# A change to a kernel

A Trainium2 kernel in Tile for eight cores. Each change is traced through the code before it is run; then its result is given, and at the end why.

## The inputs

From the reference program:

~~~python
kernel_name = 'mk_adj_ffn_d1_adj_r2_e5c3f9'
~~~

The reference program's inputs, by name, type and shape, before any split over the cores:

~~~text
x: bfloat16 [2048, 512]
adj: bfloat16 [2048, 2048]
L0_gnn_W_seq: bfloat16 [512, 512]
L0_gnn_a1: bfloat16 [32]
L0_gnn_a2: bfloat16 [32]
L0_gnn_W_out: bfloat16 [512, 512]
L0_gnn_b_out: bfloat16 [512]
L0_ffn_router_w: bfloat16 [512, 8]
L0_ffn_w1: bfloat16 [8, 512, 2048]
L0_ffn_w2: bfloat16 [8, 2048, 512]
~~~

## The kernel

This version passes the check below.

~~~python
import numpy as np
import ml_dtypes
import concourse.bass as bass
from concourse import mybir
A = mybir.AluOpType
AF = mybir.ActivationFunctionType
AX = mybir.AxisListType
BF = mybir.dt.bfloat16
F32 = mybir.dt.float32
F16 = mybir.dt.float16
I32 = mybir.dt.int32
G8 = [list(range(8))]
R8 = ("core_a", "core_b", "hbm")
SAFE = 40.0
H, DH, D, N, F, E, C = 16, 32, 512, 2048, 2048, 8, 256
NA = 6
ND = 6
NP = 4
NB = ND + NP
PW = 33
VO, WO, NO, DO = 0, H * PW, H * PW + 2 * NB, H * PW + 2 * NB + 2 * NA
MW = DO + NA * PW
def input_shard_spec():
    return {
        "x": (R8, None),
        "adj": (R8, None),
        "L0_ffn_w1": (R8, None, None),
        "L0_ffn_w2": (R8, None, None),
    }
def _consts():
    p = np.arange(128)
    ident = np.eye(128)
    bmask = np.zeros((128, 4, 2, H))
    for c in range(4):
        for q in range(4):
            bmask[32 * q : 32 * q + 32, c, :, 4 * c + q] = 1.0
    tri_incl = (p[:, None] <= p[None, :]).astype(np.float64)
    tri_str = (p[:, None] < p[None, :]).astype(np.float64)
    ones = np.ones((128, 128))
    iota = np.tile(np.arange(128)[None, :], (128, 1))
    tok = np.zeros((128, 16, 2))
    for k in range(16):
        r, t = divmod(k, 2)
        tok[:, k, 0] = r * 256 - 4096
        tok[:, k, 1] = 2 * p + t
    t1 = np.concatenate([ident, bmask.reshape(128, 128), np.tile(np.eye(32), (4, 1))], axis=1)
    t2 = np.concatenate([tri_incl, tri_str, ones, iota, iota + 1, tok.reshape(128, 32)], axis=1)
    esel = np.zeros((16, 16, 128))
    for h in range(16):
        esel[h, h, :] = 1.0
    bf = ml_dtypes.bfloat16
    return t1.astype(bf), t2.astype(bf), esel.reshape(16, 2048).astype(bf)
def kernel(tc, ins, outs):
    nc = tc.nc
    V, S, P, T = nc.vector, nc.scalar, nc.gpsimd, nc.tensor
    x, adj, out = ins["x"], ins["adj"], outs[0]
    t1_np, t2_np, esel_np = _consts()
    t1_d = nc.inline_tensor(t1_np, name="ctable1")
    t2_d = nc.inline_tensor(t2_np, name="ctable2")
    esel_d = nc.inline_tensor(esel_np, name="cesel")
    RW = D + 4
    x1n_all_d = nc.dram_tensor("x1n_all", [N, RW // 2], F32)
    with (
        tc.sbuf_pool(name="main", bufs=1) as sb,
        tc.sbuf_pool(name="work", bufs=2) as wk,
        tc.psum_pool(name="psJ", bufs=1) as pj,
    ):
        at_cm = tc.sbuf_pool(name="att", bufs=1)
        at = at_cm.__enter__()
        xs = sb.tile([128, 2, D], BF, name="xs")
        nc.sync.dma_start(out=xs[:], in_=x[:, :].rearrange("(p t) f -> p t f", t=2))
        ct1 = sb.tile([128, 288], BF, name="ct1")
        nc.sync.dma_start(out=ct1[:], in_=t1_d[:, :])
        ident = ct1[:, 0:128]
        bmask = ct1[:, 128:256].rearrange("p (c w h) -> p c w h", c=4, w=2)
        mod32 = ct1[:, 256:288]
        wseq = [at.tile([128, D], BF, name=f"wseq{k}") for k in range(4)]
        for k in range(4):
            nc.sync.dma_start(out=wseq[k][:], in_=ins["L0_gnn_W_seq"][k * 128 : (k + 1) * 128, :])
        avec = at.tile([128, 2, DH], BF, name="avec")
        for w, nm in enumerate(("L0_gnn_a1", "L0_gnn_a2")):
            nc.sync.dma_start(out=avec[:, w], in_=ins[nm][:].partition_broadcast(128))
        adjn = [at.tile([128, N], BF, name=f"adjn{t}") for t in range(2)]
        for t in range(2):
            nc.sync.dma_start(out=adjn[t][:], in_=adj[:, :].rearrange("(p t) j -> p t j", t=2)[:, t])
        esel = at.tile([16, 16, 128], BF, name="esel")
        nc.sync.dma_start(out=esel[:], in_=esel_d[:, :].rearrange("k (h p) -> k h p", h=16))
        ct2 = sb.tile([128, 672], BF, name="ct2")
        nc.sync.dma_start(out=ct2[:], in_=t2_d[:, :])
        tri_i, tri_s, ones = ct2[:, 0:128], ct2[:, 128:256], ct2[:, 256:384]
        iota, iota1, tokc = ct2[:, 384:512], ct2[:, 512:640], ct2[:, 640:672]
        rw = sb.tile([128, 4, E + 1], BF, name="rw")
        nc.sync.dma_start(out=rw[:, :, 0:E], in_=ins["L0_ffn_router_w"][:, :].rearrange("(k p) e -> p k e", p=128))
        bout = sb.tile([1, D], BF, name="bout")
        nc.sync.dma_start(out=bout[:], in_=ins["L0_gnn_b_out"][:].unsqueeze(0))
        mine = [at.tile([128, MW // 2], F32, name=f"mine{t}") for t in range(2)]
        every = [at.tile([128, 8, MW // 2], F32, name=f"every{t}") for t in range(2)]
        def send(cc, sem, out_ap, in_ap, repeat=None, rearrange=None):
            inc = cc.remote_dma_broadcast_einops(out_ap, in_ap, remote_sem=sem, repeat=repeat, rearrange=rearrange)
            trigger = cc.last_trigger
            cc.wait_inc(sem, inc, acquire=[out_ap])
            return trigger
        def group(outs_, stream):
            return tc.collective(replica_groups=G8, shared_outs=outs_, sems=len(outs_), stream=stream)
        def after(later, earlier):
            tc.add_manual_dep(later.ins, earlier.ins.name, mybir.DependencyInfo(
                mybir.DependencyClass.NoSync, mybir.DependencyReason.SCHED_ONLY), reason="issue order on one engine")
        def order(*ops):
            for later, earlier in zip(ops[1:], ops):
                after(later, earlier)
        P.memset(rw[:, :, E : E + 1], 1.0)
        wz = sb.tile([128, 256], BF, name="wz")
        P.memset(wz[:], 0.0)
        spare = pj.tile([128, 512], F32, name="spare")
        def warm(n, rhs, behind=None, lhs=None):
            lhs = wz[:, 0:128] if lhs is None else lhs
            for _ in range(n):
                op = T.matmul(spare[0 : lhs.shape[-1], 256 : 256 + rhs.shape[-1]], lhs, rhs, start=True, stop=True)
                if behind is not None:
                    after(op, behind)
            return op
        warm(16, wz[:])
        dummy = sb.tile([128, 1], F32, name="dummy")
        V.memset(dummy[:], 0.0)
        S.activation(dummy[:], dummy[:], AF.Exp)
        mhalf = sb.tile([128, 1], F32, name="mhalf")
        V.memset(mhalf[:], -0.5)
        def row_stats(src, mv, rs, t, marks=None):
            st = wk.tile([128, 6], F32, name="bnst")
            V.bn_stats(st[:], src)
            V.bn_aggr(mv[:, t], st[:])
            op = V.tensor_scalar(mv[:, t, 1:2], mv[:, t, 1:2], 1e-5, None, A.add)
            if marks is not None:
                marks.append(op)
            P.tensor_tensor(rs[:, t : t + 1], mv[:, t, 1:2], mhalf[:], A.pow)
        mv1 = sb.tile([128, 2, 2], F32, name="mv1")
        rs1 = sb.tile([128, 2], F32, name="rs1")
        score = at.tile([128, 2, 2 * H], F32, name="score")
        sclip = at.tile([128, 2, 2 * H], F32, name="sclip")
        s2m = at.tile([128, 2, H + 1], F32, name="s2m")
        s2all = at.tile([128, 8, 2, H + 1], F32, name="s2all")
        xc = at.tile([128, 2, D], BF, name="xc")
        for t in range(2):
            row_stats(xs[:, t], mv1, rs1, t)
            V.tensor_scalar(xc[:, t], xs[:, t], mv1[:, t, 0:1], None, A.subtract)
        acf = at.tile([128, 2], F32, name="acf")
        bd = at.tile([128, 4, 2, H], BF, name="bd")
        asel = at.tile([128, 2, DH], F32, name="asel")
        V.tensor_tensor(asel[:], avec[:], mod32.unsqueeze(1).broadcast_to([128, 2, DH]), A.mult)
        V.tensor_reduce(acf[:], asel[:], AX.X, A.add)
        for w in range(2):
            V.tensor_scalar(bd[:, :, w], bmask[:, :, w], acf[:, w : w + 1], None, A.mult)
        wT = at.tile([128, 4, 4, 128], BF, name="wT")
        wa = at.tile([128, 4, 2 * H], BF, name="wa")
        u = at.tile([128, 2, H], BF, name="u")
        brs = at.tile([128, 2, H], F32, name="brs")
        winv = at.tile([128, 2, NA], F32, name="winv")
        xcT = at.tile([128, 4, 256], BF, name="xcT")
        uT = at.tile([16, 256], BF, name="uT")
        diag = at.tile([128, 2, NA, 128], BF, name="diag")
        U = at.tile([128, NB, 256], BF, name="U")
        adjT = at.tile([128, 16, 256], BF, name="adjT")
        ident16 = sb.tile([128, 128], F16, name="ident16")
        P.tensor_copy(ident16[:], ident)
        ncr = sb.tile([128, E], F32, name="ncr")
        with tc.psum_pool(name="psA", bufs=3) as pa:
            for t in range(2):
                pt = pa.tile([128, 4, 128], BF, name="ptA")
                for k in range(4):
                    T.transpose(pt[:, k], xc[:, t, k * 128 : (k + 1) * 128], ident)
                V.tensor_copy(xcT[:, :, t * 128 : (t + 1) * 128], pt[:])
            pwa = pa.tile([128, 4, 2 * H], F32, name="psm", bufs=2)
            for k in range(4):
                pt = pa.tile([128, 4, 128], BF, name="ptA")
                for c in range(4):
                    T.transpose(pt[:, c], wseq[k][:, c * 128 : (c + 1) * 128], ident)
                S.copy(wT[:, k], pt[:])
                for c in range(4):
                    T.matmul(pwa[:, k], wT[:, k, c], bd[:, c].rearrange("p w h -> p (w h)"), start=(c == 0), stop=(c == 3))
            deg = sb.tile([128, 2], F32, name="deg")
            iso = sb.tile([128, 2], F32, name="iso")
            junk2 = at.tile([128, N], BF, name="junk2", bufs=1)
            junk = at.tile([128, N], BF, name="junk", bufs=1)
            deg0_op = V.tensor_scalar(junk[:], adjn[0][:], 1.0, 0.0, A.mult, A.add, accum_out=deg[:, 0:1])
            deg1_op = S.activation(junk2[:], adjn[1][:], AF.Copy, accum_out=deg[:, 1:2])
            fixes = []
            for t in range(2):
                V.tensor_scalar(iso[:, t : t + 1], deg[:, t : t + 1], 0.0, None, A.is_equal)
                fixes.append(V.tensor_scalar(adjn[t][:], adjn[t][:], iso[:, t : t + 1], None, A.max))
            wa_copy = V.tensor_copy(wa[:], pwa[:])
            after(wa_copy, deg0_op)
            last_v = []
            ag_cm = group([e[:] for e in every], "values")
            ag = ag_cm.__enter__()
            for t in range(2):
                psc = pa.tile([128, 2 * H], F32, name="psm", bufs=2)
                pseq = pa.tile([128, D], F32, name="pseq", bufs=2)
                for k in range(4):
                    psc_op = T.matmul(psc[:], xcT[:, k, t * 128 : (t + 1) * 128], wa[:, k], start=(k == 0), stop=(k == 3))
                for k in range(4):
                    seq_op = T.matmul(pseq[:], xcT[:, k, t * 128 : (t + 1) * 128], wseq[k][:], start=(k == 0), stop=(k == 3))
                m = mine[t][:].bitcast(BF)
                vv = m[:, VO : VO + H * PW].rearrange("p (h c) -> p h c", c=PW)
                V.tensor_scalar(score[:, t], psc[:], rs1[:, t : t + 1], None, A.mult)
                V.tensor_scalar(sclip[:, t], score[:, t], SAFE, -SAFE, A.min, A.max)
                S.activation(vv[:, :, DH], sclip[:, t, H : 2 * H], AF.Exp)
                S.activation(winv[:, t], sclip[:, t, H : H + NA], AF.Exp, scale=-0.8)
                S.activation(m[:, WO:NO].rearrange("p (h two) -> p h two", two=2),
                             sclip[:, t, H + NA :].unsqueeze(2).broadcast_to([128, NB, 2]), AF.Exp, scale=-0.8)
                u_op = S.activation(u[:, t], sclip[:, t, 0:H], AF.Exp, scale=0.8)
                V.tensor_scalar(brs[:, t], vv[:, :, DH], rs1[:, t : t + 1], None, A.mult)
                V.tensor_scalar(m[:, NO:DO].bitcast(F32), winv[:, t], -1.0, None, A.mult)
                V.tensor_tensor(vv[:, :, 0:DH], pseq[:].rearrange("p (h d) -> p h d", d=DH),
                                brs[:, t].unsqueeze(2).broadcast_to([128, H, DH]), A.mult)
                last_v.append(V.tensor_tensor(
                    m[:, DO:].rearrange("p (h c) -> p h c", c=PW), vv[:, 0:NA, :],
                    winv[:, t].unsqueeze(2).broadcast_to([128, NA, PW]), A.mult))
                send(ag, ag.sems[t], every[t][:], mine[t][:], repeat="R p f -> S p R f")
            ag_cm.__exit__(None, None, None)
            order(last_v[0], last_v[1], fixes[0], fixes[1])
            after(deg1_op, u_op)
            after(psc_op, seq_op)
            warm_op = warm(14, wz[:], psc_op)
            P.tensor_copy(s2m[:, :, 0:H], score[:, :, H:])
            sabs = at.tile([128, 2, 2 * H], F32, name="sabs")
            P.tensor_scalar(sabs[:], score[:], -1.0, None, A.mult)
            after(V.tensor_tensor(sabs[:], sabs[:], score[:], A.max), fixes[1])
            V.tensor_reduce(s2m[:, :, H], sabs[:], AX.X, A.max)
            with group([s2all[:].rearrange("p r t c -> p r (t c)")], "scores") as cc:
                send(cc, cc.sems[0], s2all[:].rearrange("p r t c -> p r (t c)"), s2m[:].rearrange("p t c -> p (t c)"),
                     repeat="R p f -> S p R f")
            put = pa.tile([16, 256], BF, name="psm", bufs=2)
            for t in range(2):
                after(T.transpose(put[:, t * 128 : (t + 1) * 128], u[:, t], ident), warm_op)
            uT_op = V.tensor_copy(uT[:], put[:])
            order(last_v[1], uT_op, fixes[0])
            P.tensor_tensor(diag[:], ident.unsqueeze(1).unsqueeze(1).broadcast_to([128, 2, NA, 128]),
                            u[:, :, 0:NA].unsqueeze(3).broadcast_to([128, 2, NA, 128]), A.mult)
            adjn_j = [a[:].rearrange("p (r q s) -> p r s q", r=8, s=2) for a in adjn]
            for kk in range(NB // 2):
                pu = pa.tile([128, 2, 256], F32, name="pseq", bufs=2)
                for q in range(2):
                    T.matmul(pu[:, q], esel[:, NA + 2 * kk + q, :], uT[:], start=True, stop=True)
                (V.tensor_copy if kk in (1, 3) else S.copy)(U[:, 2 * kk : 2 * kk + 2], pu[:])
                warm(2, wz[:])
            def transpose_adj(s, pool):
                for t in range(2):
                    for r0 in (0, 4):
                        if pool is None:
                            pt = spare[:, 0:256].bitcast(BF).rearrange("p (q f) -> p q f", q=4)
                        else:
                            pt = pool.tile([128, 4, 128], BF, name="ptA")[:]
                        for q in range(4):
                            T.transpose(pt[:, q], adjn_j[t][:, r0 + q, s], ident)
                        k0 = 8 * s + r0
                        (S.copy if t == 0 or s == 1 else V.tensor_copy)(adjT[:, k0 : k0 + 4, t * 128 : (t + 1) * 128], pt)
            transpose_adj(0, pa)
            transpose_adj(1, pa)
        smax = at.tile([128, 1], F32, name="smax")
        sflag = at.tile([128, 1], BF, name="sflag")
        flag = at.tile([1, 1], I32, name="flag")
        wout = sb.tile([128, 4, D], BF, name="wout")
        w1s = sb.tile([128, 4, F], BF, name="w1s")
        w2s = sb.tile([128, 16, D], BF, name="w2s")
        for w in (wout, w1s, w2s):
            P.tensor_copy(w[:, 0, 0:1], every[1][:, 7, 0:1].bitcast(BF)[:, 0:1])
        nc.sync.dma_start(out=wout[:], in_=ins["L0_gnn_W_out"][:, :].rearrange("(k p) f -> p k f", p=128))
        w1d = ins["L0_ffn_w1"][0].rearrange("(k p) f -> p k f", p=128)
        nc.sync.dma_start(out=w1s[:], in_=w1d)
        nc.sync.dma_start(out=w2s[:], in_=ins["L0_ffn_w2"][0].rearrange("(k p) f -> p k f", p=128))
        xsT = [sb.tile([128, 4, 128], BF, name=f"xsT{t}") for t in range(2)]
        hid = [sb.tile([128, D], F16, name=f"hid{t}") for t in range(2)]
        with tc.psum_pool(name="psX", bufs=3) as px, tc.psum_pool(name="psB", bufs=1) as pb:
            acc = [[pb.tile([128, 8, PW], F32, name=f"acc{t}{g}") for g in range(2)] for t in range(2)]
            for kk in range(16):
                s, r = divmod(kk, 8)
                first, last = kk == 0, kk == 15
                ev = every[s][:, r].bitcast(BF)
                vk = ev[:, VO : VO + H * PW].rearrange("p (h c) -> p h c", c=PW)
                w2k = ev[:, WO:NO].rearrange("p (h two) -> p h two", two=2)
                nwk = ev[:, NO:DO].bitcast(F32)
                wA = at.tile([128, NA, 256], BF, name="wA", bufs=3)
                wD = at.tile([128, ND, 256], BF, name="wD", bufs=5)
                wP = at.tile([128, NP, 256], BF, name="wP", bufs=5)
                for g in range(NA // 2):
                    xp = px.tile([128, 2, 256], F32, name="xp")
                    for t in range(2):
                        T.matmul(xp[:, :, t * 128 : (t + 1) * 128], adjn_j[t][:, r, s], diag[:, t, 2 * g : 2 * g + 2],
                                 start=True, stop=True)
                    for q in range(2):
                        h = 2 * g + q
                        S.activation(wA[:, h], xp[:, q], AF.Relu, bias=nwk[:, h : h + 1])
                for eng, w, h0, n in ((P, wP, ND, NP), (V, wD, 0, ND)):
                    V.tensor_tensor(
                        w[:].rearrange("p h (i two) -> p h i two", two=2),
                        U[:, h0 : h0 + n].rearrange("p h (i two) -> p h i two", two=2),
                        w2k[:, h0 : h0 + n].unsqueeze(2).broadcast_to([128, n, 128, 2]), A.max)
                    mask_op = eng.tensor_tensor(w[:], w[:], adjT[:, kk].unsqueeze(1).broadcast_to([128, n, 256]), A.mult)
                for t in range(2):
                    sl = slice(t * 128, (t + 1) * 128)
                    dn_op = T.matmul(acc[t][0][:, 0:NA], adjT[:, kk, sl], ev[:, DO:], start=first, stop=False)
                    if kk == 15:
                        after(dn_op, flag_loads[0])
                    for h in range(H):
                        w = wA[:, h] if h < NA else (wD[:, h - NA] if h < NA + ND else wP[:, h - NA - ND])
                        pv_op = T.matmul(acc[t][h // 8][:, h % 8], w[:, sl], vk[:, h],
                                 start=first and h == 8, stop=last and h % 8 == 7)
                if kk == 8:
                    flag_in = V.tensor_reduce(smax[:], s2all[:].rearrange("p r t c -> p (r t) c")[:, :, H], AX.X, A.max)
                    after(flag_in, mask_op)
                    V.tensor_scalar(sflag[:], smax[:], SAFE, None, A.is_gt)
                if kk == 10:
                    after(T.matmul(spare[0:1, 0:1], sflag[:], ones[:, 0:1], start=True, stop=True), pv_op)
                if kk == 12:
                    after(V.tensor_copy(flag[:], spare[0:1, 0:1]), mask_op)
                if kk == 13:
                    ET = mybir.EngineType
                    flag_loads, (unsafe,) = nc.values_load_multi_w_load_instructions(
                        flag[0:1, 0:1], engines=(ET.PE, ET.Pool, ET.Activation, ET.DVE, ET.SP), min_val=0, max_val=128)
                if kk in (4, 6):
                    t = (kk - 4) // 2
                    pt = spare[:, 0:256].bitcast(BF).rearrange("p (q f) -> p q f", q=4)
                    for q in range(4):
                        tr = T.transpose(pt[:, q], xs[:, t, q * 128 : (q + 1) * 128], ident)
                        if q == 0:
                            after(tr, pv_op)
                    S.copy(xsT[t][:], pt)
                if kk == 7:
                    for q in range(4):
                        tr = T.matmul(spare[:, 256 : 256 + E], ones, rw[:, q, 0:E], start=(q == 0), stop=(q == 3))
                        if q == 0:
                            after(tr, pv_op)
                if kk == 9:
                    after(V.tensor_scalar(ncr[:], spare[:, 256 : 256 + E], -1.0 / D, None, A.mult), mask_op)
                if kk == 14:
                    warm(8, wA[:, NA - 1], pv_op)
            with tc.If(unsafe > 0, preferred_fallthrough_block=False):
                s2_d = nc.dram_tensor("s2_row", [8, 128, 2], F32)
                with tc.sbuf_pool(name="fb", bufs=1) as fb:
                    for t in range(2):
                        for g in range(2):
                            V.memset(acc[t][g][:, :, DH], 1.0)
                    for g in range(2):
                        with tc.For_i(0, 8) as hh:
                            h = hh + 8 * g
                            s2h = fb.tile([128, 8, 2], F32, name="s2h")
                            V.tensor_copy(s2h[:].unsqueeze(3), s2all[:, :, :, bass.ds(h, 1)])
                            nc.sync.dma_start(out=s2_d[:, :, :].rearrange("r p s -> p r s"), in_=s2h[:])
                            s2b = fb.tile([128, N], F32, name="s2b")
                            nc.sync.dma_start(out=s2b[:], in_=s2_d[:, :, :].rearrange("r p s -> (r p s)").partition_broadcast(128))
                            vh = fb.tile([128, 2, 8, DH], BF, name="vh")
                            rb = fb.tile([128, 8], F32, name="rb")
                            for s in range(2):
                                ev = every[s][:].bitcast(BF)[:, :, bass.ds(h * PW, PW)]
                                V.reciprocal(rb[:], ev[:, :, DH])
                                V.tensor_tensor(vh[:, s], ev[:, :, 0:DH], rb[:].unsqueeze(2).broadcast_to([128, 8, DH]), A.mult)
                            for t in range(2):
                                sc = fb.tile([128, N], F32, name="sc")
                                lk = fb.tile([128, N], F32, name="lk")
                                pr = fb.tile([128, N], BF, name="pr")
                                prT = fb.tile([128, 16, 128], BF, name="prT")
                                mxr = fb.tile([128, 1], F32, name="mxr")
                                den = fb.tile([128, 1], F32, name="den")
                                V.tensor_scalar(sc[:], s2b[:], score[:, t, bass.ds(h, 1)], None, A.add)
                                V.scalar_tensor_tensor(lk[:], sc[:], 0.2, sc[:], A.mult, A.max)
                                V.tensor_scalar(sc[:], adjn[t][:], -1.0, 65500.0, A.add, A.mult)
                                V.tensor_tensor(lk[:], lk[:], sc[:], A.add)
                                V.tensor_reduce(mxr[:], lk[:], AX.X, A.max)
                                V.tensor_scalar(mxr[:], mxr[:], -1.0, None, A.mult)
                                S.activation(pr[:], lk[:], AF.Exp, bias=mxr[:], accum_out=den[:])
                                prj = pr[:].rearrange("p (r q s) -> p s r q", r=8, s=2)
                                for gg in range(4):
                                    ptp = px.tile([128, 2, 256], F32, name="xp")[:, 0].bitcast(BF).rearrange("p (q f) -> p q f", q=4)
                                    for q in range(4):
                                        T.transpose(ptp[:, q], prj[:, gg // 2, 4 * (gg % 2) + q], ident)
                                    V.tensor_copy(prT[:, 4 * gg : 4 * gg + 4], ptp)
                                pv = px.tile([128, 2, 256], F32, name="xp")[:, 0, 0:DH]
                                for k in range(16):
                                    T.matmul(pv, prT[:, k], vh[:, k // 8, k % 8], start=(k == 0), stop=(k == 15))
                                V.reciprocal(den[:], den[:])
                                V.tensor_scalar(acc[t][g][:, bass.ds(hh, 1), 0:DH], pv.unsqueeze(1), den[:], None, A.mult)
            for t in range(2):
                for g in range(2):
                    rec = wk.tile([128, 8], F32, name="rec")
                    V.reciprocal(rec[:], acc[t][g][:, :, DH])
                    V.tensor_tensor(hid[t][:, g * 256 : (g + 1) * 256].rearrange("p (h d) -> p h d", d=DH),
                                    acc[t][g][:, :, 0:DH], rec[:].unsqueeze(2).broadcast_to([128, 8, DH]), A.mult)
        at_cm.__exit__(None, None, None)
        po_cm = tc.sbuf_pool(name="post", bufs=1, reuse_waits="tile")
        po = po_cm.__enter__()
        lg = sb.tile([128, 2, E], F32, name="lg")
        x1b = [sb.tile([128, D], BF, name=f"x1b{t}") for t in range(2)]
        x1n = [sb.tile([128, RW // 2], F32, name=f"x1n{t}") for t in range(2)]
        mean2 = [w[:, D // 2 : D // 2 + 1] for w in x1n]
        rs2 = [w[:, D // 2 + 1 : D // 2 + 2] for w in x1n]
        x1all = [po.tile([128, 8, D], BF, name=f"x1all{t}") for t in range(2)]
        oh = sb.tile([128, E, 2], BF, name="oh")
        gt = sb.tile([128, E, 2], BF, name="gt")
        rt = sb.tile([128, 8, 2], BF, name="rt")
        gr = sb.tile([128, 8, 2], BF, name="gr")
        x1n_rows = x1n_all_d[:, :].rearrange("(R p t) f -> t p R f", R=8, t=2)
        with tc.psum_pool(name="psC", bufs=2, reuse_waits="tile") as pc:
            ag_cm = group([x1n_rows[0], rt[:], x1n_rows[1], x1all[0][:, :, 0:256]], "rows")
            ag = ag_cm.__enter__()
            ebs, pzs, hidTs = [], [], []
            for t in range(2):
                pz = pc.tile([128, D], F32, name="pz")
                pzs.append(pz)
                hidTs.append(wk.tile([128, 4, 128], F16, name="hidT"))
            def turn(t, behind):
                for q in range(2):
                    pt = pc.tile([128, 2, 128], F16, name="ptH", bufs=3)
                    for k in (2 * q, 2 * q + 1):
                        tr = T.transpose(pt[:, k % 2], hid[t][:, k * 128 : (k + 1) * 128], ident16[:])
                        after(tr, behind)
                        behind = tr
                    if t == 0:
                        S.copy(hidTs[t][:, 2 * q : 2 * q + 2], pt[:])
                    else:
                        V.tensor_copy(hidTs[t][:, 2 * q : 2 * q + 2], pt[:])
                return tr
            def bias(t, behind):
                op = T.matmul(pzs[t][:], ones[0:1, :], bout[:], start=True, stop=False)
                after(op, behind)
                return op
            def proj(t, ks, behind):
                for k in ks:
                    op = T.matmul(pzs[t][:], hidTs[t][:, k], wout[:, k], start=False, stop=(k == 3))
                    after(op, behind)
                return op
            op = proj(0, range(4), turn(0, bias(0, pv_op)))
            op = bias(1, turn(1, op))
            op = warm(5, wz[:], proj(1, range(4), op))
            pls = []
            for t in range(2):
                pl = pc.tile([128, E + 1], F32, name="pl")
                for k in range(4):
                    after(T.matmul(pl[:], xsT[t][:, k], rw[:, k], start=(k == 0), stop=False), op)
                pls.append(pl)
            elus, elu0 = [None], []
            for t in range(2):
                pz = pzs[t]
                ez = wk.tile([128, D], F32, name="ez")
                eb = wk.tile([128, D], F16, name="eb")
                lo, hi = slice(0, 256), slice(256, D)
                if t == 0:
                    V.tensor_scalar(ez[:, lo], pz[:, lo], 0.0, -1.0, A.min, A.mult)
                    S.activation(ez[:, hi], pz[:, hi], AF.Relu, scale=-1.0)
                    for h in (lo, hi):
                        S.activation(ez[:, h], ez[:, h], AF.Exp, scale=-1.0)
                    for h in (lo, hi):
                        elu0.append(V.scalar_tensor_tensor(eb[:, h], ez[:, h], -1.0, pz[:, h], A.add, A.max))
                else:
                    S.activation(ez[:], pz[:], AF.Relu, scale=-1.0)
                    S.activation(ez[:], ez[:], AF.Exp, scale=-1.0)
                    elus.append(V.scalar_tensor_tensor(eb[:], ez[:], -1.0, pz[:], A.add, A.max))
                ebs.append(eb)
            def stats(t):
                parts = [slice(0, 256), slice(256, D)] if t == 0 else [slice(0, D)]
                st = wk.tile([128, 2, 6], F32, name="bnst")
                ops = [V.tensor_tensor(x1b[t][:, h], ebs[t][:, h], xs[:, t, h], A.add) for h in parts]
                ops += [V.bn_stats(st[:, i], x1b[t][:, h]) for i, h in enumerate(parts)]
                ops += [
                    V.bn_aggr(x1n[t][:, D // 2 : RW // 2 ], st[:, 0 : len(parts)]),
                    V.tensor_scalar(rs2[t], rs2[t], 1e-5, None, A.add),
                ]
                P.tensor_tensor(rs2[t], rs2[t], mhalf[:], A.pow)
                return ops
            def normed(t):
                return V.tensor_scalar(x1n[t][:, 0 : D // 2].bitcast(BF), x1b[t][:], mean2[t], rs2[t], A.subtract, A.mult)
            def logits(t):
                pt2 = pc.tile([128, 4, 128], F16, name="ptH", bufs=3)
                for k in range(4):
                    T.transpose(pt2[:, k], ebs[t][:, k * 128 : (k + 1) * 128], ident16[:])
                ebT = wk.tile([128, 4, 128], F16, name="ebT")
                S.copy(ebT[:], pt2[:])
                for k in range(4):
                    T.matmul(pls[t][:], ebT[:, k], rw[:, k], start=False, stop=(k == 3))
                sums = sb.tile([128, 1], F32, name=f"sums{t}")
                return [
                    V.tensor_copy(sums[:], pls[t][:, E : E + 1]),
                    V.scalar_tensor_tensor(lg[:, t], ncr[:], sums[:], pls[t][:, 0:E], A.mult, A.add),
                ]
            st0, lg0, no0 = stats(0), logits(0), normed(0)
            inc3 = ag.remote_dma_broadcast_einops(x1all[0][:, :, 0:256], x1b[0][:, 0:256], remote_sem=ag.sems[3], repeat="R p f -> S p R f")
            inc0 = ag.remote_dma_broadcast_einops(x1n_rows[0], x1n[0][:], remote_sem=ag.sems[0], repeat="R p f -> S p R f")
            trig_t0 = ag.last_trigger
            lg1, st1 = logits(1), stats(1)
            order(*elu0, *st0, elus[1], no0, st1[0], st1[1], *lg0, st1[2], *lg1, st1[3])
            mx = sb.tile([128, 2], F32, name="mx")
            cand = sb.tile([128, 2, E], F32, name="cand")
            first_i = sb.tile([128, 2], F32, name="first_i")
            iob = iota[:, 0:E].unsqueeze(1).broadcast_to([128, 2, E])
            mx_op = V.tensor_reduce(mx[:], lg[:], AX.X, A.max)
            after(mx_op, st1[3])
            V.tensor_tensor(cand[:], lg[:], mx[:].unsqueeze(2).broadcast_to([128, 2, E]), A.is_lt)
            V.scalar_tensor_tensor(cand[:], cand[:], 100.0, iob, A.mult, A.add)
            V.tensor_reduce(first_i[:], cand[:], AX.X, A.min)
            oh_op = V.tensor_tensor(oh[:].rearrange("p e t -> p t e"), iob,
                                    first_i[:].unsqueeze(2).broadcast_to([128, 2, E]), A.is_equal)
            trig_oh = send(ag, ag.sems[1], rt[:], oh[:], rearrange="R p S f -> S p R f")
            no1 = normed(1)
            after(no1, oh_op)
            nmx = sb.tile([128, 2], F32, name="nmx")
            es = sb.tile([128, 2], F32, name="es")
            ejunk = sb.tile([128, 2, E], F32, name="ejunk")
            for t in range(2):
                after(V.scalar_tensor_tensor(nmx[:, t : t + 1], mx[:, t : t + 1], -1.0, rs2[t], A.mult, A.mult), no1)
                S.activation(ejunk[:, t], lg[:, t], AF.Exp, bias=nmx[:, t : t + 1], scale=rs2[t],
                             accum_out=es[:, t : t + 1])
            gate = sb.tile([128, 2], F32, name="gate")
            V.reciprocal(gate[:], es[:])
            V.tensor_copy(gt[:], gate[:].unsqueeze(1).broadcast_to([128, E, 2]))
            inc1 = ag.remote_dma_broadcast_einops(x1n_rows[1], x1n[1][:], remote_sem=ag.sems[2], repeat="R p f -> S p R f")
            tc.declare_no_dep(ag.last_trigger.ins, trig_t0.ins, reason="the two exchanges write different rows")
            ag.wait_inc(ag.sems[0], inc0, acquire=[x1n_rows[0]])
            ag.wait_inc(ag.sems[2], inc1, acquire=[x1n_rows[1]])
            ag.wait_inc(ag.sems[3], inc3, acquire=[x1all[0][:, :, 0:256]])
            ag_cm.__exit__(None, None, None)
            with group([gr[:]], "gate") as cc:
                trig_gate = send(cc, cc.sems[0], gr[:], gt[:], rearrange="R p S f -> S p R f")
            S.activation(dummy[:], es[:, 0:1], AF.Gelu_apprx_tanh)
            V.scalar_tensor_tensor(x1b[1][:, 0:1], rt[:, 0, 0:1], 0.0, x1b[1][:, 0:1], A.mult, A.add)
            with group([x1all[1][:]], "residual1") as cc:
                send(cc, cc.sems[0], x1all[1][:], x1b[1][:], repeat="R p f -> S p R f")
            pair = sb.tile([128, 8], BF, name="pair")
            V.tensor_tensor(pair[:], rt[:, :, 0], rt[:, :, 1], A.add)
            op = warm(7, wz[:], lhs=oh[:].rearrange("p e t -> p (e t)"))
            ppos = pc.tile([128, 8, 2], F32, name="pl")
            for t in range(2):
                after(T.matmul(ppos[:, :, t], tri_i, rt[:, :, 0], start=(t == 0), stop=False), op)
                T.matmul(ppos[:, :, t], tri_s if t == 0 else tri_i, rt[:, :, 1], start=False, stop=False)
            for d in range(1, 8):
                op = T.matmul(ppos[:, d:8, :], ones, pair[:, 0 : 8 - d].unsqueeze(2).broadcast_to([128, 8 - d, 2]),
                              start=False, stop=(d == 7))
            warm(6, wz[:], op)
            slot = sb.tile([128, 16], F32, name="slot")
            upper = sb.tile([128, 16], F32, name="upper")
            row2 = sb.tile([128, 16, 2], BF, name="row2")
            V.tensor_tensor(slot[:].rearrange("p (r t) -> p r t", t=2), rt[:], ppos[:], A.mult)
            V.tensor_scalar(upper[:], slot[:], 128.5, None, A.is_ge)
            V.scalar_tensor_tensor(row2[:], upper[:].unsqueeze(2).broadcast_to([128, 16, 2]), -128.0,
                                   slot[:].unsqueeze(2).broadcast_to([128, 16, 2]), A.mult, A.add)
            perm = po.tile([128, 16, 128], BF, name="perm")
            tk = tokc.rearrange("p (k c) -> p k c", c=2)
            ext = sb.tile([128, 16, 2, 2], BF, name="ext")
            extg = sb.tile([128, 16, 2], BF, name="extg")
            ub = upper[:].unsqueeze(2).broadcast_to([128, 16, 2])
            P.tensor_tensor(ext[:, :, 1], tk, ub, A.mult)
            P.tensor_tensor(ext[:, :, 0], tk, ext[:, :, 1], A.subtract)
            for eng, k, n in ((V, 0, 4), (V, 4, 4), (V, 8, 5), (V, 13, 3)):
                eng.tensor_tensor(
                    perm[:, k : k + n].rearrange("p k (c two) -> p k c two", two=2),
                    iota1.rearrange("p (c two) -> p c two", two=2).unsqueeze(1).broadcast_to([128, n, 64, 2]),
                    row2[:, k : k + n].unsqueeze(2).broadcast_to([128, n, 64, 2]), A.is_equal)
            pidx = pc.tile([128, 2], F32, name="pl")
            for k in range(16):
                for v in range(2):
                    pi = T.matmul(pidx[:], perm[:, k], ext[:, k, :, v], start=(k == 0 and v == 0), stop=(k == 15 and v == 1))
                if k in (3, 7):
                    warm(1, wz[:, 0:128], pi)
            idx = sb.tile([128, 2], I32, name="idx")
            V.tensor_scalar(idx[:], pidx[:], 4096.0, None, A.add)
            xg = [po.tile([128, RW // 2], F32, name=f"xg{c}") for c in range(2)]
            for c in range(2):
                P.memset(xg[c][:], 0.0)
            gath = []
            for c in range(2):
                gath.append(P.indirect_dma_start(
                    out=xg[c][:], out_offset=None, in_=x1n_all_d[:, :],
                    in_offset=bass.IndirectOffsetOnAxis(ap=idx[:, c : c + 1], axis=0),
                    bounds_check=N - 1, oob_is_err=False))
            idx_all = sb.tile([128, 8, 2], I32, name="idx_all")
            with group([idx_all[:]], "index") as cc:
                after(send(cc, cc.sems[0], idx_all[:], idx[:], repeat="R p f -> S p R f"), gath[1])
            after(trig_gate, gath[1])
            warm(14, perm[:, 14:16].rearrange("p k c -> p (k c)"))
            gsl = sb.tile([128, 2], F32, name="gsl")
        scat, xgT_ops, x1g_ops = [], [], []
        yall = [po.tile([128, 8, D], BF, name=f"yall{c}") for c in range(2)]
        with tc.psum_pool(name="psD", bufs=2, reuse_waits="tile") as pd:
            xgT = [po.tile([128, 4, 128], BF, name=f"xgT{c}") for c in range(2)]
            grk = gr[:].rearrange("p r t -> p (r t)")
            V.tensor_tensor(extg[:, :, 1], grk, upper[:], A.mult)
            eg = V.tensor_tensor(extg[:, :, 0], grk, extg[:, :, 1], A.subtract)
            pgt = pd.tile([128, 2], F32, name="ptD", bufs=3)
            for c in range(2):
                pt = pd.tile([128, 4, 128], BF, name="ptD", bufs=3)
                for k in range(4):
                    tr = T.transpose(pt[:, k], xg[c][:, k * 64 : (k + 1) * 64].bitcast(BF), ident)
                    if c == 1:
                        after(tr, pg)
                xgT_ops.append(V.tensor_copy(xgT[c][:], pt[:]))
                if c == 0:
                    after(xgT_ops[0], eg)
                    for k in range(16):
                        pg = T.matmul(pgt[:], perm[:, k], extg[:, k], start=(k == 0), stop=(k == 15))
                        after(pg, tr)
            V.tensor_copy(gsl[:], pgt[:])
            gone = sb.tile([128, 1], F32, name="gone")
            landed = P.memset(gone[:], 0.0)
            order(gath[1], landed, P.tensor_copy(gone[:], mhalf[:]), P.tensor_copy(x1b[0][:, 256:257], x1b[0][:, 256:257]))
            with group([x1all[0][:, :, 256:512]], "residual0") as cc:
                send(cc, cc.sems[0], x1all[0][:, :, 256:512], x1b[0][:, 256:512], repeat="R p f -> S p R f")
            after(P.tensor_copy(x1all[1][:, 0, 0:1], x1all[1][:, 0, 0:1]), landed)
            for t in (1, 0):
                nc.sync.dma_start(out=out[:, :].rearrange("(R p t) f -> t p R f", R=8, t=2)[t], in_=x1all[t][:])
            ag_cm = group([yall[c][:, :, g * 256 : (g + 1) * 256] for c in range(2) for g in range(2)], "expert")
            ag = ag_cm.__enter__()
            for c in range(2):
                hT = po.tile([128, 16, 128], BF, name=f"hT{c}")
                for f in range(0, 16, 4):
                    ph = pd.tile([128, 4, 128], F32, name="ph", bufs=2)
                    for q in range(4):
                        for k in range(4):
                            g1 = T.matmul(ph[:, q], w1s[:, k, (f + q) * 128 : (f + q + 1) * 128], xgT[c][:, k],
                                      start=(k == 0), stop=(k == 3))
                        if c == 0 and f == 0:
                            after(g1, pg)
                    S.activation(hT[:, f : f + 4], ph[:], AF.Gelu_apprx_tanh)
                sd = sb.tile([128, 1], F32, name=f"sd{c}")
                after(V.tensor_scalar(sd[:], xg[c][:, D // 2 + 1 : D // 2 + 2], 1e-30, None, A.max), xgT_ops[1])
                V.reciprocal(sd[:], sd[:])
                x1g = po.tile([128, D], BF, name=f"x1g{c}")
                x1g_op = V.tensor_scalar(x1g[:], xg[c][:, 0 : D // 2].bitcast(BF), sd[:], xg[c][:, D // 2 : D // 2 + 1], A.mult, A.add)
                after(x1g_op, xgT_ops[1])
                yo = [po.tile([128, 256], BF, name=f"yo{c}{g}") for g in range(2)]
                nosync = mybir.DependencyInfo(mybir.DependencyClass.NoSync, mybir.DependencyReason.SCHED_ONLY)
                why = "part of the first scatters are issued ahead of the second exchange"
                hold = None
                for g in range(2):
                    cs = slice(g * 256, (g + 1) * 256)
                    py = pd.tile([128, 256], F32, name="py")
                    for f in range(16):
                        T.matmul(py[:], hT[:, f], w2s[:, f, cs], start=(f == 0), stop=(f == 15))
                    V.scalar_tensor_tensor(yo[g][:], py[:], gsl[:, c : c + 1], x1g[:, cs], A.mult, A.add)
                    if c == 1:
                        for pr in (scat[3 + g :4 + g]):
                            hold = P.tensor_copy(yo[g][:, 0:1], yo[g][:, 0:1])
                            tc.add_manual_dep(hold.ins, pr.ins.name, nosync, reason=why)
                    send(ag, ag.sems[2 * c + g], yall[c][:, :, cs], yo[g][:], repeat="R p f -> S p R f")
                for cc_, r in ([(0, r) for r in range(4)] if c == 0 else [(0, r) for r in range(4, 8)] + [(1, r) for r in range(8)]):
                    sc = P.indirect_dma_start(
                        out=out[:, :], out_offset=bass.IndirectOffsetOnAxis(ap=idx_all[:, r, cc_ : cc_ + 1], axis=0),
                        in_=yall[cc_][:, r], in_offset=None, bounds_check=N - 1, oob_is_err=False)
                    if hold is not None:
                        tc.add_manual_dep(sc.ins, hold.ins.name, nosync, reason=why)
                    for pr in scat:
                        tc.declare_no_dep(sc.ins, pr.ins, reason="scattered rows are disjoint")
                    scat.append(sc)
            ag_cm.__exit__(None, None, None)
        po_cm.__exit__(None, None, None)
~~~

## The check

Each version is built for the chip and then run in the instruction-level simulator with its race detector on. The run must end, and the outputs must be finite and agree with the reference within bounds. A version can fail by a data race, a semaphore race, a deadlock, NaN or inf, wrong values, a read of memory that it has not written, or a refusal by the build. The simulator fills memory that was never written with NaN and refuses most reads of bytes that still belong to an earlier tile. Tile gives a tile its slot at its first write; tiles of one tag take their slots in the order in which the code first writes them, while other ready work may be reordered; a deadlock over slots is found when the kernel is built.

## Change 1, to the kernel above

~~~diff
--- before.py
+++ after.py
@@ -440,17 +440,18 @@
             elus, elu0 = [None], []
             for t in range(2):
                 pz = pzs[t]
-                ez = wk.tile([128, D], F32, name="ez")
                 eb = wk.tile([128, D], F16, name="eb")
                 lo, hi = slice(0, 256), slice(256, D)
                 if t == 0:
-                    V.tensor_scalar(ez[:, lo], pz[:, lo], 0.0, -1.0, A.min, A.mult)
-                    S.activation(ez[:, hi], pz[:, hi], AF.Relu, scale=-1.0)
-                    for h in (lo, hi):
-                        S.activation(ez[:, h], ez[:, h], AF.Exp, scale=-1.0)
-                    for h in (lo, hi):
-                        elu0.append(V.scalar_tensor_tensor(eb[:, h], ez[:, h], -1.0, pz[:, h], A.add, A.max))
+                    ezs = [wk.tile([128, 256], F32, name=f"ez{i}") for i in range(2)]
+                    V.tensor_scalar(ezs[0][:], pz[:, lo], 0.0, -1.0, A.min, A.mult)
+                    S.activation(ezs[1][:], pz[:, hi], AF.Relu, scale=-1.0)
+                    for e in ezs:
+                        S.activation(e[:], e[:], AF.Exp, scale=-1.0)
+                    for e, h in zip(ezs, (lo, hi)):
+                        elu0.append(V.scalar_tensor_tensor(eb[:, h], e[:], -1.0, pz[:, h], A.add, A.max))
                 else:
+                    ez = wk.tile([128, D], F32, name="ez")
                     S.activation(ez[:], pz[:], AF.Relu, scale=-1.0)
                     S.activation(ez[:], ez[:], AF.Exp, scale=-1.0)
                     elus.append(V.scalar_tensor_tensor(eb[:], ez[:], -1.0, pz[:], A.add, A.max))
~~~

### Trace

1. The diff has one hunk with three parts, all in the ELU loop.
 - `ez = wk.tile([128, D], F32, name="ez")` leaves the common head and moves into the `else` branch. It concerns pool `work`, tag `ez`, bufs=2.
 - For t = 0, `ezs` holds two `[128, 256]` F32 tiles named `ez0` and `ez1`: two new tags in `work`, each with 2 slots.
 - The t = 0 operations use `ezs[0][:]` and `ezs[1][:]` in place of `ez[:, lo]` and `ez[:, hi]`. The PSUM operand `pz` and `eb` keep their slices.

2. Does each new name get written before it is read? `V.tensor_scalar(ezs[0][:], pz[:, lo], ...)` writes columns 0..255 of `ez0`, and `S.activation(ezs[1][:], pz[:, hi], AF.Relu, scale=-1.0)` writes all of `ez1`. The loop `for e in ezs` then applies Exp in place to each, and `zip(ezs, (lo, hi))` reads `ez0` against `pz[:, 0:256]` and `ez1` against `pz[:, 256:512]`. The widths are 256 on both sides. Arithmetic: min(z,0)*-1 is relu(-z), Exp with scale -1 gives exp(min(z,0)), and the last operation takes max(that - 1, z). Values are as before.

3. Are the operands legal? Each `scalar_tensor_tensor` has one PSUM input (`pz`) and one SBUF input (the new tile), which meets the limit of one PSUM tensor input per VectorE instruction. All start at partition 0. That closes.

4. Does splitting the tile drop an order that was needed? The two halves of the old `ez` were disjoint columns. On `ez0`, the ScalarE Exp depends on the VectorE write, and the VectorE final reads the Exp result. On `ez1` the first two operations are on ScalarE and the last on VectorE. Every pair goes through one tile, so Tile tracks it and emits the waits. The VectorE and ScalarE reads of `pz[0]` share a PSUM bank, and Tile serializes same-bank accesses within that tensor. `elu0` still gets two entries in lo, hi order, so `order(*elu0, *st0, elus[1], ...)` has the same members.

5. Can slots deadlock? `ez0`, `ez1` and `ez` are each written as one tile once, into tags of 2 slots. No tile waits for a release. That closes.

6. Space. `work` has bufs=2. Old tag `ez`: 2 x 2048 = 4096 bytes per partition. New: `ez` is still 2 x 2048 because it takes the pool's bufs=2, plus `ez0` 2 x 1024 and `ez1` 2 x 1024. Growth is 4096 bytes. Is there room? The stack is deepest in the fallback, where `main`, `work`, `att` and `fb` are open together; a sum in bytes follows, with small tiles rounded up to 32.

7. `main`: xs 2048, ct1 576, ct2 1344, rw 96, bout 1024 (one partition, but reserved on all), wz 512, ident16 256: 5856. wout 4096, w1s 16384, w2s 16384: 42720. xsT 2048, hid 2048, x1b 2048: 48864. x1n 2 x 1032, rounded to 1056: 2112, giving 50976. lg, cand, ejunk, slot, upper, row2, extg and idx_all at 64 and ext at 128: 640. About 24 tiles of 32 or less (dummy, mhalf, mv1, rs1, ncr, deg, iso, oh, gt, rt, gr, two sums, mx, first_i, nmx, es, gate, pair, idx, gsl, gone, two sd): 768. Total 52384.

8. `work` before: bnst 128, rec 64, hidT 2048, ez 4096, eb 2048, ebT 2048: 10432. After: 14528.

9. `att`: MW = 560 + 198 = 758, so a `mine` row is 379 x 4 = 1516.
 - wseq 4096, avec 128, adjn 8192, esel 4096: 16512.
 - mine 3072, every 2 x 12128 = 24256: 43840.
 - score 256, sclip 256, s2m 160, s2all 1088: 45600.
 - xc 2048, acf 32, bd 256, asel 256: 48192.
 - wT 4096, wa 256, u 64, brs 128, winv 64: 52800.
 - xcT 2048, uT 512, diag 3072, U 5120, adjT 8192: 71744.
 - junk and junk2 8192, sabs 256, smax, sflag and flag 96: 80288.
 - wA 3 x 3072 = 9216, wD 5 x 3072 = 15360, wP 5 x 2048 = 10240: 115104.

10. `fb`: s2h 64, s2b 8192, vh 1024, rb 32, sc 8192, lk 8192, pr 4096, prT 4096, mxr 32, den 32: 33952.

11. Totals. Before: 52384 + 10432 + 115104 + 33952 = 211872. After: 215968. The Trainium skill's SBUF page gives 224 KiB active per partition less 16 KiB of descriptor scratch, about 208 KiB = 212992 bytes. The passing version has 1120 bytes to spare; the changed one is 2976 over. Could the rounding account for that? Small-tile padding adds under 1 KiB in all, so the raw sum is still about 2 KiB over.

12. Does the time of use rescue it? The new tiles are written after `at_cm.__exit__`, when `att` and `fb` are gone. But `work` is opened before `att` and stays open to the end, and its slots are a fixed set of bufs per tag; `att` and `fb` sit beside it. A late first write picks a slot inside the pool and does not shrink the pool while `att` is open. If the builder instead grew a pool only at first write, the peak would fall; the printed lines do not show such growth. The later `post` pool is far smaller than `att` plus `fb`, so that phase is not the limit.

13. Weighing. Dataflow, ordering, operand rules and slots all close. The remaining fault is space: two extra tags keep their own double slots while `ez` keeps its full size, adding 4096 bytes where 1120 were free. It would be met at build, before any simulation. The forecast is a refusal for lack of SBUF, with the residual doubt resting on when a pool's space is reserved.

Verdict before the run: the build refuses it (chance of passing: 17 in 100).

### Result

The version was refused by the build.

~~~text
ValueError: Not enough space for pool "fb" with 33.15625 kb per partition, max_allocated=0 in MemoryType.SB. There was 30.09375 kb per partition left
Pool allocated at kernel.py:383
~~~

## Trying a fix

Step 11 found this. "fb" asks 33.15625 kb, its 33952 bytes; 30.09375 kb was left, so 3136 bytes lack, not 2976. Tags `ez0`, `ez1` and `ez` each hold two slots in `work` yet serve one tile; one slot each saves 4096 bytes.

~~~diff
--- before.py
+++ after.py
@@ -444,5 +444,5 @@
                 lo, hi = slice(0, 256), slice(256, D)
                 if t == 0:
-                    ezs = [wk.tile([128, 256], F32, name=f"ez{i}") for i in range(2)]
+                    ezs = [wk.tile([128, 256], F32, name=f"ez{i}", bufs=1) for i in range(2)]
                     V.tensor_scalar(ezs[0][:], pz[:, lo], 0.0, -1.0, A.min, A.mult)
                     S.activation(ezs[1][:], pz[:, hi], AF.Relu, scale=-1.0)
@@ -452,5 +452,5 @@
                         elu0.append(V.scalar_tensor_tensor(eb[:, h], e[:], -1.0, pz[:, h], A.add, A.max))
                 else:
-                    ez = wk.tile([128, D], F32, name="ez")
+                    ez = wk.tile([128, D], F32, name="ez", bufs=1)
                     S.activation(ez[:], pz[:], AF.Relu, scale=-1.0)
                     S.activation(ez[:], ez[:], AF.Exp, scale=-1.0)
~~~

The three tags take 1024 + 1024 + 2048 = 4096 bytes, exactly what the old `ez` took, so "fb" fits with 960 bytes to spare. Each tag receives one tile in the whole kernel, so no tile waits for a slot and the single slots cannot deadlock. The halves and the second row tile still occupy separate storage. What remains is a reordering that the freer halves might expose, which the tracked dependencies should cover. Chance of passing: 94 in 100.

The patched version passed the check.

The run confirms that one slot per tag is enough for the space and that the separate halves give right values; the patched version was not run on a chip. The patch cures the fault for the check and keeps the split. It gives up only second slots that no tile used. Neither hunk was tested alone, though by arithmetic one saves 2048 bytes, too few. No other place needs mending.

## Why change 1 failed

A pool's room is the sum of its tags times their slots, and it counts beside every pool still open, even for tiles written later in the code. The message shows this: `fb` is refused over tags first written after it closes. Before the change one tag, `ez`, served both values of `t` with its two slots, so nothing was reserved twice.

On a chip. The build refuses this version, so no program exists and nothing reaches a chip.

The trace in hindsight. Steps 6 to 11 decided it. The tile sums hold; only the margins in step 11, one of them repeated in step 13, are off, by 160 bytes. The sum for `fb` equals the message exactly.

Step 11's "1120 bytes to spare" and "2976 over" rest on the 212992-byte limit taken from the Trainium skill; the message puts them at 960 and 3136. The printed lines do not account for the 160 bytes between them.

Step 12 left open whether a pool grows only at first write. The refusal settles that: the `work` tags count in full while `fb` is open. The operand, order and slot arguments of steps 2 to 5 are borne out by the patched version, which keeps the same split.

To carry over. When a tile is split under new names in a pool, count every tag times its slots, including the old tag if it stays, at the point where the open pools need the most room, even if the new tiles are written after that point.
